# A change to a kernel

A Trainium2 kernel in raw Bass. Each change is traced through the code before it is run; then its result is given, and at the end why.

## The inputs

The reference program's inputs, by name, type and shape:

~~~text
x: float32 [32, 56, 56, 128]
L0_conv_norm1_g: float32 [128]
L0_conv_norm1_b: float32 [128]
L0_conv_qkv_w: float32 [384, 128]
L0_conv_qkv_b: float32 [384]
L0_conv_rel_pos_table: float32 [169, 16]
L0_conv_proj_w: float32 [128, 128]
L0_conv_proj_b: float32 [128]
L0_conv_norm2_g: float32 [128]
L0_conv_norm2_b: float32 [128]
L0_conv_fc1_w: float32 [512, 128]
L0_conv_fc1_b: float32 [512]
L0_conv_fc2_w: float32 [128, 512]
L0_conv_fc2_b: float32 [128]
~~~

## The kernel

This version passes the check below. Parts that the changes do not touch are left out, as marked.

~~~python
from contextlib import ExitStack
import numpy as np
import concourse.bass as bass
from concourse import mybir
F32 = mybir.dt.float32
F16 = mybir.dt.float16
ALU = mybir.AluOpType
ACT = mybir.ActivationFunctionType
AX_X = mybir.AxisListType.X
B, H, W, C = 32, 56, 56, 128
WS, SS = 7, 3
NH = 16
HD = C // NH
HID = 4 * C
CH = HID // C
NW = W // WS
WT = WS * WS
BT = NW * WT
TP = 2 * W
PAIRS_OF_IMAGES = B // 2
BANDS = H // WS
STEPS = BANDS * PAIRS_OF_IMAGES
EDGE = (BANDS - 1) * PAIRS_OF_IMAGES
HB = NH // 2
NG, NR = 4, 4
GQ, EQ = 4, 4
HP = 64
MAX_ROWS = 2 * WT
MASK_ROWS = MAX_ROWS + 2
BIAS_ROWS = MASK_ROWS + 8
KP = HP + WT
VC = 32
EPS = 1e-5
HALVES = ((0, 4), (4, 7))
W_SCALE = 64.0
LOW_SCALE = 2048.0
def swin_block_kernel(nc, x, wqT, wkT, wvT, wvpT, wpT, w1T, w2T, cols, rows, table_k, table_q, ident, eye,
                      mxq_fixed, own_rows, parts, classes_k, classes_q, spread, out):
    xr = x.rearrange("b h w c -> (b h) w c")
    outr = out.rearrange("b h w c -> (b h) w c")
    ctx = ExitStack()
    def sb(name, shape, dt=F32):
        return ctx.enter_context(nc.sbuf_tensor(name, shape, dt))
    def sem(name):
        return ctx.enter_context(nc.semaphore(name))
    with ctx:
        w_p = sb("w_p", [C, C])
        wq_hi, wq_lo, wk_hi, wk_lo, wv_hi, wv_lo = (
            sb(n, [C, C], F16) for n in ("wq_hi", "wq_lo", "wk_hi", "wk_lo", "wv_hi", "wv_lo"))
        w1_hi, w1_lo = (sb(n, [C, HID], F16) for n in ("w1_hi", "w1_lo"))
        w_2 = sb("w_2", [C, CH, C])
        col = sb("col", [C, 7 + CH])
        G1, B1, G2, B2, BQ, BK, BV, BF = range(8)
        proj_b = sb("proj_b", [TP, C])
        fc2_b = sb("fc2_b", [TP, C])
        idn = sb("idn", [C, C])
        eye_k = sb("eye_k", [C, 4, 2, HP], F16)
        own = sb("own", [C, 2])
        is_part = sb("is_part", [C, 2])
        bias = sb("bias", [C, 2, NW, HB * WT], F16)
        scrap = sb("scrap", [1, 1])
        half = sb("half", [TP, WS])
        x_in = sb("x_in", [TP, WS, C])
        st1, st2 = sb("st1", [TP, WS, 6]), sb("st2", [TP, WS, 6])
        mv1, mv2 = sb("mv1", [TP, WS, 2]), sb("mv2", [TP, WS, 2])
        ve1, ve2 = sb("ve1", [TP, WS]), sb("ve2", [TP, WS])
        rs1, rs2 = sb("rs1", [TP, WS]), sb("rs2", [TP, WS])
        mr1, mr2 = sb("mr1", [TP, WS]), sb("mr2", [TP, WS])
        nm1, nm2 = sb("nm1", [TP, WS]), sb("nm2", [TP, WS])
        z1, z2 = x_in, sb("z2", [TP, WS, C])
        yT_hi, yT_lo = ([sb(f"{n}{e}", [C, NW, 2, HP], F16) for e in range(2)] for n in ("yT_hi", "yT_lo"))
        q_hi, q_lo, k_hi, k_lo = (sb(n, [C, 2, BT], F16) for n in ("q_hi", "q_lo", "k_hi", "k_lo"))
        mx_q = [sb(f"mx_q{e}", [C, GQ, 2 * BT], F16) for e in range(2)]
        mx_k = sb("mx_k", [C, GQ, EQ, 2 * BT], F16)
        st_q = [sb(f"st_q{e}", [C, GQ, EQ, 2 * BT], F16) for e in range(2)]
        st_k = [sb(f"st_k{e}", [C, GQ, 2 * BT], F16) for e in range(2)]
        neg_max = sb("neg_max", [C, 2, NW, HB])
        neg_maxT = sb("neg_maxT", [C, 2, WT], F16)
        v_own = sb("v_own", [C, NW, NH, VC])
        probs = sb("probs", [C, 2, NH * WT])
        pv_sb = sb("pv_sb", [C, NG, BT])
        oT_raw = sb("oT_raw", [C, 2, BT])
        sums = sb("sums", [C, 2, WT])
        r_hi, r_lo = (sb(n, [C, 2, WT], F16) for n in ("r_hi", "r_lo"))
        r_rows = sb("r_rows", [2 * NH, NW, 2 * WT], F16)
        sel = sb("sel", [2 * NH, C], F16)
        oT = sb("oT", [C, WS, TP])
        yT = oT[:, :, :].rearrange("p i c -> p (i c)").rearrange("p (m w q) -> p m w q", m=2, w=NW)
# ... lines 89 to 95 left out
        part_hi, part_lo = (hid[:, 2, :].bitcast(F16).rearrange("p (a c) -> p a c", a=2)[:, a] for a in range(2))
        w_1, bv_wide = hid[:, 3, 0:HID], hid[:, 3, HID:HID + TP]
        w_q, w_k, w_v, w_vp = (oT_raw[:, k // 3, (k % 3) * C:(k % 3 + 1) * C] for k in range(4))
        strips_k, strips_q = (nc.dram_tensor(n, [WS, NH, (2 * WS - 1) * WS], F32, kind="Internal").ap()
                              for n in ("strips_k", "strips_q"))
        ps = ctx.enter_context(nc.psum_tensor("ps", [C, 8, 512], F32))
        def tokens_of(bank):
            return ps[:, bank:bank + 2, :].rearrange("p b (i c) -> p (b i) c", c=C)
        maxT_ps = ps[:, 7, 3 * C:4 * C]
# ... lines 105 to 123 left out
        N_MX, N_ST, N_NEG, N_O, N_SUM, N_RR = (16 * k for k in (5, 15, 4, 2, 2, 2))
        def v_place(im, b):
            rows_ = slice(HP * im, HP * im + WT)
            return v_own[rows_, 4 * b:4 * b + 4, :, :].rearrange("p w h (d s) -> p w h d s", s=4)[:, :, :, :, im]
        def v_made(im, b):
            rows_ = slice(HP * im, HP * im + WT)
            return ps[rows_, 6 + b, :].rearrange("p (w h d) -> p w h d", w=4, h=NH)
        def exists(n):
            return 0 <= n < STEPS
        def past(n, k):
            return n > k
        def loads(n, edge):
            return 64 * (n + 1) - 32 * EDGE if edge else 32 * (n + 1)
        def band_dmas(eng, dram, tile, n, edge, store, signal):
            for im in range(2):
                if edge:
                    base = (n - EDGE) * (2 * H) + im * H
                    pieces = ((base + H - WS + SS, 0, WS - SS), (base, WS - SS, SS))
                else:
                    base = (n % PAIRS_OF_IMAGES) * (2 * H) + (n // PAIRS_OF_IMAGES) * WS + SS + im * H
                    pieces = ((base, 0, WS),)
                for row, i0, k in pieces:
                    d = dram[bass.ds(row, k), :, :].rearrange("r w c -> w r c")
                    s = tile[W * im:W * im + W, i0:i0 + k, :]
                    eng.dma_start(d if store else s, s if store else d).then_inc(signal, 16)
        def turns(body):
            for t in range(-2, STEPS + 3):
                body(t, lambda n: n >= EDGE, lambda k: (t + k) % 2)
        N_W, N_CONST = 10, 7
        block = ctx.enter_context(nc.Block())
        @block.sync
        def _(sp):
# ... lines 156 to 163 left out
            sp.dma_start(w_2[:, :, :], w2T.rearrange("(a p) n -> p a n", p=C)).then_inc(s_w, 16)
            sp.dma_start(proj_b[:, :], rows[0:1, :].to_broadcast([TP, C])).then_inc(s_w, 16)
            sp.dma_start(fc2_b[:, :], rows[1:2, :].to_broadcast([TP, C])).then_inc(s_w, 16)
            sp.wait_ge(s_bd1, 16 * 2 * WS)
            sp.wait_ge(s_zero, 1)
            for i in range(WS):
                span = slice((WS - 1 - i) * WS, (WS - 1 - i) * WS + WT)
                for copy in range(2):
                    r = copy * WT + WS * i
                    sp.dma_start(bias_k[r:r + WS, :, :], strips_k[:, :, span]).then_inc(s_bd2, 16)
                r = 32 * (i // 3) + 1 + i % 3
                sp.dma_start(bias_q[r:r + 4 * WS:4, :, :], strips_q[:, :, span]).then_inc(s_bd2, 16)
            sp.dma_start(bias_k[MASK_ROWS:BIAS_ROWS, :, :], classes_q).then_inc(s_bd2, 16)
            r = 32 * (WS // 3) + 1 + WS % 3
            sp.dma_start(bias_q[r:r + 4 * 8:4, :, :], classes_k).then_inc(s_bd2, 16)
            def body(t, edge, odd):
# ... lines 180 to 188 left out
                    for im in range(2):
                        sp.dma_start(oT_raw[:, im, :], pv_sb[im:C:4, :, :]).then_inc(s_o_dma, 16)
                n = t + 2
                if exists(n) and n != 0:
                    sp.wait_ge(s_t1, n)
                    band_dmas(sp, xr, x_in, n, edge(n), False, s_x)
                n = t
                if exists(n):
                    sp.wait_ge(s_negT, n + 1)
                    for par in range(2):
                        for im in range(2):
                            row = MAX_ROWS + im
                            sp.dma_start(bias[row:row + 1, par, :, :].rearrange("p w c -> p (w c)"),
                                         neg_maxT[HP * par:HP * (par + 1), im, :]).then_inc(s_neg_dma, 16)
                n = t - 1
                if exists(n):
                    if past(n, 0):
                        sp.wait_ge(s_spread, n)
                    sp.wait_ge(s_r_lo, n + 1)
                    for k, r_part in enumerate((r_hi, r_lo)):
                        sp.dma_start(r_rows[NH * k:NH * (k + 1), :, :],
                                     r_part[:, :, :].rearrange("p m q -> p (m q)")).then_inc(s_rr_dma, 16)
                n = t + 1
                if exists(n):
                    if past(n, 0):
                        sp.wait_ge(s_rows, NW * n)
                    else:
                        sp.wait_ge(s_init, 2)
                        sp.wait_ge(s_initp, 1)
                    sp.wait_ge(s_hi, 4 * (n + 1))
                    sp.dma_start(mx_q[edge(n)][0:C:4, :, :],
                                 q_hi[:, :, :].rearrange("c m q -> c (m q)")).then_inc(s_mx_dma, 16)
                    for e in range(EQ):
                        sp.dma_start(mx_k[32 * e:32 * (e + 1):4, :, e, :],
                                     k_hi[32 * e:32 * (e + 1), :, :].rearrange("c m q -> c (m q)")
                                     ).then_inc(s_mx_dma, 16)
                    if past(n, 1):
                        sp.wait_ge(s_st, NW * (n - 1))
                    if past(n, 0):
                        sp.wait_ge(s_st_dma, N_ST * n)
                    sp.wait_ge(s_lo, 4 * (n + 1))
                    for term, (qq, kk) in enumerate(((q_hi, k_hi), (q_hi, k_lo), (q_lo, k_hi))):
                        sp.dma_start(st_k[odd(1)][term:C:4, :, :],
                                     kk[:, :, :].rearrange("c m q -> c (m q)")).then_inc(s_st_dma, 16)
                        for e in range(EQ):
                            sp.dma_start(st_q[odd(1)][32 * e + term:32 * (e + 1):4, :, e, :],
                                         qq[32 * e:32 * (e + 1), :, :].rearrange("c m q -> c (m q)")
                                         ).then_inc(s_st_dma, 16)
                n = t - 3
                if exists(n):
                    sp.wait_ge(s_fin, 2 * (n + 1))
                    band_dmas(sp, outr, y_out, n, edge(n), True, s_stored)
                n = t
                if exists(n):
                    if past(n, 0):
                        sp.wait_ge(s_x1, 2 * n)
                    band_dmas(sp, xr, x_res, n, edge(n), False, s_xres_dma)
            turns(body)
            sp.wait_ge(s_stored, loads(STEPS - 1, True))
        @block.gpsimd
        def _(pool):
            for dst, src in ((idn, ident), (own, own_rows), (is_part, parts), (sel, spread)):
                pool.dma_start(dst[:, :], src).then_inc(s_const, 16)
            pool.dma_start(eye_k[:, :, :, :], eye).then_inc(s_const, 16)
            for e in range(2):
                pool.dma_start(mx_q[e][:, :, :], mxq_fixed[e]).then_inc(s_const, 16)
            nc.gpsimd.memset(half[:, :], -0.5)
            for e in range(2):
                nc.gpsimd.memset(st_q[e][:, :, :, :], 0.0)
                nc.gpsimd.memset(yT_hi[e][:, :, :, :], 0.0)
                nc.gpsimd.memset(yT_lo[e][:, :, :, :], 0.0)
                last = nc.gpsimd.memset(st_k[e][:, :, :], 0.0)
            last.then_inc(s_initp, 1)
            def norm(n, s_mom, mv, ve, s_ve, rs, s_rs, mr, s_mr, nm, s_nm, src, z, s_free, s_z):
                pool.wait_ge(s_mom, n + 1)
                nc.gpsimd.tensor_scalar(ve[:, :], mv[:, :, 1], 1.0, EPS, ALU.mult, ALU.add).then_inc(s_ve, 1)
                pool.wait_ge(s_ve, n + 1)
                nc.gpsimd.tensor_tensor(rs[:, :], ve[:, :], half[:, :], ALU.pow).then_inc(s_rs, 1)
                pool.wait_ge(s_rs, n + 1)
                nc.gpsimd.tensor_tensor(mr[:, :], mv[:, :, 0], rs[:, :], ALU.mult).then_inc(s_mr, 1)
                pool.wait_ge(s_mr, n + 1)
                nc.gpsimd.tensor_scalar(nm[:, :], mr[:, :], -1.0, 0.0, ALU.mult, ALU.add).then_inc(s_nm, 1)
                pool.wait_ge(s_nm, n + 1)
                if past(n, 0):
                    pool.wait_ge(s_free, n)
                for i in range(WS):
                    last = nc.gpsimd.tensor_scalar(z[:, i, :], src[:, i, :], rs[:, i:i + 1], nm[:, i:i + 1],
                                                   ALU.mult, ALU.add)
                last.then_inc(s_z, 1)
            def body(t, edge, odd):
                n = t - 1
                if exists(n):
                    pool.wait_ge(s_rsum, n + 1)
                    if past(n, 0):
                        pool.wait_ge(s_rr_dma, N_RR * n)
                    nc.gpsimd.tensor_scalar(r_hi[:, :, :], sums[:, :, :], 1.0, 0.0,
                                            ALU.mult, ALU.add).then_inc(s_r_hi, 1)
                    pool.wait_ge(s_r_hi, n + 1)
                    nc.gpsimd.tensor_tensor(sums[:, :, :], sums[:, :, :], r_hi[:, :, :],
                                            ALU.subtract).then_inc(s_r_rest, 1)
                    pool.wait_ge(s_r_rest, n + 1)
                    nc.gpsimd.tensor_scalar(r_lo[:, :, :], sums[:, :, :], LOW_SCALE, 0.0,
                                            ALU.mult, ALU.add).then_inc(s_r_lo, 1)
                    if n == 0:
                        pool.wait_ge(s_w, 16 * N_W)
                        pool.wait_ge(s_init, 2)
                    pool.wait_ge(s_xres_dma, loads(n, edge(n)))
                    nc.gpsimd.tensor_tensor(x_res[:, :, :], x_res[:, :, :],
                                            proj_b[:, :].unsqueeze(1).to_broadcast([TP, WS, C]),
                                            ALU.add).then_inc(s_xres, 1)
                n = t - 2
                if exists(n):
                    if past(n, 0):
                        pool.wait_ge(s_fin, 2 * n)
                    nc.gpsimd.tensor_tensor(x1_b[:, :, :], x1[:, :, :],
                                            fc2_b[:, :].unsqueeze(1).to_broadcast([TP, WS, C]),
                                            ALU.add).then_inc(s_x1b, 1)
                n = t + 2
                if exists(n):
                    norm(n, s_ln1, mv1, ve1, s_ve1, rs1, s_rs1, mr1, s_mr1, nm1, s_nm1, x_in, z1, s_t1, s_z1)
                n = t - 1
                if exists(n):
                    norm(n, s_ln2, mv2, ve2, s_ve2, rs2, s_rs2, mr2, s_mr2, nm2, s_nm2, x1, z2, s_t2, s_z2)
            turns(body)
        @block.scalar
        def _(act):
            act.wait_ge(s_w, 16 * N_W)
            nc.scalar.mul(w_q, w_q, HD ** -0.5).then_inc(s_inita, 1)
            nc.scalar.mul(col[:, BQ:BQ + 1], col[:, BQ:BQ + 1], HD ** -0.5).then_inc(s_inita, 1)
            act.wait_ge(s_inita, 2)
            def load_table(function):
                nc.scalar.activation(scrap[:, :], col[0:1, 0:1], function)
            def exp_pair(n, w):
                if w >= 2 or past(n, 0):
                    act.wait_ge(s_pv, NW * n + w - 1)
                act.wait_ge(s_st, NW * n + w + 1)
                b = 2 + 2 * (w % 2)
                nc.scalar.activation(probs[0:KP, w % 2, :].rearrange("p (b c) -> p b c", b=2),
                                     ps[0:KP, b:b + 2, 0:HB * WT], ACT.Exp).then_inc(s_exp, 1)
            def copy_pv(n, w):
                act.wait_ge(s_pv, NW * n + w + 1)
                if w == 0 and past(n, 0):
                    act.wait_ge(s_o_dma, N_O * n)
                    act.wait_ge(s_sum_dma, N_SUM * n)
                nc.scalar.activation(pv_sb[:, :, w * WT:(w + 1) * WT],
                                     ps[:, 6 + w % 2, 0:NG * WT].rearrange("p (g q) -> p g q", g=NG),
                                     ACT.Copy).then_inc(s_pv_sb, 1)
            def gelu(n, m):
                c, (i0, i1) = m % CH, HALVES[m // CH]
                if m % CH == 0 and past(n, 0):
                    act.wait_ge(s_fc2, 2 * n - 1 + m // CH)
                act.wait_ge(s_fc1, 2 * CH * n + m + 1)
                nc.scalar.activation(hid[:, c, i0 * TP:i1 * TP], ps[:, 2 + m % 4, 0:(i1 - i0) * TP],
                                     ACT.Gelu, bias=col[:, BF + c:BF + c + 1], scale=1 / W_SCALE).then_inc(s_gelu, 1)
            def body(t, edge, odd):
                if exists(t - 1):
                    copy_pv(t - 1, NW - 1)
                n = t + 1
                if exists(n):
                    act.wait_ge(s_t1, n + 1)
                    if past(n, 0):
                        act.wait_ge(s_y_lo, n)
                    src = tokens_of(0)[:, 0:WS, 0:TP].rearrange("p i (m c) -> p i m c", m=2)
                    dst = yT[:, :, :, :].rearrange("p m w (i j) -> p m w i j", i=WS)
                    last_w = NW - 1
                    kept = WS - SS
                    def put(o, a):
                        return nc.scalar.activation(o, a, ACT.Copy)
                    for im in range(2):
                        put(dst[:, im, 0:last_w, :, :].rearrange("p w i j -> p i w j"),
                            src[:, :, im, SS:SS + last_w * WS].rearrange("p i (w j) -> p i w j", j=WS))
                    put(dst[:, :, last_w, :, 0:kept].rearrange("p m i j -> p i m j"),
                        src[:, :, :, W - kept:W])
                    put(dst[:, :, last_w, :, kept:WS].rearrange("p m i j -> p i m j"),
                        src[:, :, :, 0:SS]).then_inc(s_yT, 1)
                n = t - 2
                if exists(n):
                    act.wait_ge(s_t2, n + 1)
                    if past(n, 0):
                        act.wait_ge(s_fc1, 2 * CH * n)
                    for i0, i1 in HALVES:
                        nc.scalar.activation(h_hi[:, i0 * TP:i1 * TP].rearrange("p (i c) -> p i c", c=TP),
                                             tokens_of(2)[:, i0:i1, 0:TP], ACT.Copy).then_inc(s_h_hi, 1)
                n = t + 1
                if exists(n):
                    if past(n, 0):
                        act.wait_ge(s_mx_dma, N_MX * n)
                        act.wait_ge(s_st_dma, N_ST * n)
                    for j, (hi, bank, b) in enumerate(((k_hi, 0, BK), (k_hi, 1, BK), (q_hi, 4, BQ), (q_hi, 5, BQ))):
                        act.wait_ge(s_qk, 4 * n + j + 1)
                        nc.scalar.activation(hi[:, j % 2, :], ps[:, bank, 0:BT], ACT.Identity,
                                             bias=col[:, b:b + 1]).then_inc(s_hi, 1)
                if exists(t - 2):
                    load_table(ACT.Gelu)
                    for m in range(2 * CH):
                        gelu(t - 2, m)
                if exists(t):
                    load_table(ACT.Exp)
                n = t
                if exists(n):
                    if past(n, 0):
                        act.wait_ge(s_pv, NW * n)
                    else:
                        act.wait_ge(s_init, 2)
                    for b in range(2):
                        act.wait_ge(s_v, 2 * n + b + 1)
                        nc.scalar.activation(v_place(1, b), v_made(1, b), ACT.Copy).then_inc(s_vown_b, 1)
                if exists(t):
                    for w in range(NW):
                        exp_pair(t, w)
                        if w > 0:
                            copy_pv(t, w - 1)
            turns(body)
        @block.vector
        def _(dve):
            steps = [0]
            def then(ins):
                steps[0] += 1
                ins.then_inc(s_bt, 1)
                dve.wait_ge(s_bt, steps[0])
            def stats(src, st, rows_):
                for i in range(*rows_):
                    last = nc.vector.bn_stats(st[:, i, :], src[:, i, :])
                return last
            def aggregate(n, st, s_st_, mv, s_mv):
                dve.wait_ge(s_st_, n + 1)
                for i in range(WS):
                    last = nc.vector.bn_aggr(mv[:, i, :], st[:, i, :])
                last.then_inc(s_mv, 1)
            def norm1(n, edge):
                dve.wait_ge(s_x, loads(n, edge(n)))
                if past(n, 0):
                    dve.wait_ge(s_z1, n)
                stats(x_in, st1, (0, WS)).then_inc(s_st1, 1)
                aggregate(n, st1, s_st1, mv1, s_ln1)
            nc.vector.memset(hid[:, 0:2, :], 0.0).then_inc(s_zero, 1)
            norm1(0, lambda n: False)
            nc.vector.memset(bv_wide, 0.0)
            then(nc.vector.memset(v_own[:, :, :, :], 0.0))
            dve.wait_ge(s_const, 16 * N_CONST)
            dve.wait_ge(s_w, 16 * N_W)
            for im in range(2):
                nc.vector.tensor_copy(v_own[0:KP, :, :, 2 + im].rearrange("p w h -> p (w h)"),
                                      own[0:KP, im:im + 1].to_broadcast([KP, NW * NH]))
            dve.wait_ge(s_inita, 2)
            dve.wait_ge(s_w_split, 1)
            then(nc.vector.tensor_tensor(col[:, BQ:BQ + 3], col[:, BQ:BQ + 3], ps[:, 7, 3 * C:3 * C + 3], ALU.add))
            for ww, w_hi, w_lo in ((w_q, wq_hi, wq_lo), (w_k, wk_hi, wk_lo), (w_v, wv_hi, wv_lo)):
                then(nc.vector.tensor_scalar(ww, ww, col[:, G1:G1 + 1], None, ALU.mult))
                then(nc.vector.tensor_copy(w_hi[:, :], ww))
                then(nc.vector.tensor_tensor(w_lo[:, :], ww, w_hi[:, :], ALU.subtract))
            nc.vector.tensor_scalar(bv_wide, bv_wide, col[:, BV:BV + 1], None, ALU.add).then_inc(s_bv, 1)
            dve.wait_ge(s_bp_mm, 1)
            then(nc.vector.tensor_tensor(col[:, BF:BF + CH], col[:, BF:BF + CH], ps[:, 7, 2 * C:2 * C + CH], ALU.add))
            then(nc.vector.tensor_scalar(w_1, w_1, col[:, G2:G2 + 1], W_SCALE, ALU.mult, ALU.mult))
            then(nc.vector.tensor_copy(w1_hi[:, :], w_1))
            then(nc.vector.tensor_tensor(w1_lo[:, :], w_1, w1_hi[:, :], ALU.subtract))
            then(nc.vector.tensor_tensor(proj_b[:, :], proj_b[:, :], ps[0:TP, 6, 0:C], ALU.add))
            dve.wait_ge(s_bd2, 16 * (3 * WS + 2))
            flat_k = hid[:, 0, :]
            then(nc.vector.tensor_copy(part_hi, flat_k))
            then(nc.vector.tensor_tensor(part_lo, flat_k, part_hi, ALU.subtract))
            then(nc.vector.tensor_scalar(part_lo, part_lo, is_part[:, 1:2], None, ALU.mult))
            then(nc.vector.scalar_tensor_tensor(part_hi, part_hi, is_part[:, 0:1], part_lo, ALU.mult, ALU.add))
            nc.vector.tensor_copy(bias[:, :, :, :], part_hi.rearrange("p (b c) -> p b c", b=2).unsqueeze(2).to_broadcast(
                [C, 2, NW, HB * WT]))
            then(nc.vector.tensor_copy(mx_k[:, :, :, :].rearrange("p g e (u k) -> p (g e) u k", k=WT),
                                       bias_q.unsqueeze(2).to_broadcast([C, NH, 2 * NW, WT])))
            nc.vector.tensor_copy(part_lo[:, 0:1], own[:, 0:1]).then_inc(s_init, 2)
            def finish(n, p, edge):
                i0, i1 = HALVES[p]
                if p == 0:
                    dve.wait_ge(s_x1b, n + 1)
                    if past(n, 0):
                        dve.wait_ge(s_stored, loads(n - 1, edge(n) and edge(n - 1)))
                dve.wait_ge(s_fc2, 2 * n + p + 1)
                nc.vector.tensor_tensor(y_out[:, i0:i1, :], tokens_of(6)[0:TP, i0:i1, :], x1_b[:, i0:i1, :],
                                        ALU.add).then_inc(s_fin, 1)
            def row_maxima(n, w):
                dve.wait_ge(s_rows, NW * n + w + 1)
                if w == 0 and past(n, 0):
                    dve.wait_ge(s_maxT, n)
                nc.vector.tensor_reduce(
                    neg_max[0:KP, :, w, :],
                    ps[0:KP, 0:2, 0:HB * WT].rearrange("p b (h k) -> p b h k", k=WT),
                    AX_X, ALU.max, negate=True).then_inc(s_max, 1)
            def body(t, edge, odd):
                n = t
                if exists(n):
                    dve.wait_ge(s_maxT, n + 1)
                    if past(n, 0):
                        dve.wait_ge(s_neg_dma, N_NEG * n)
                    nc.vector.tensor_copy(neg_maxT[:, :, :],
                                          maxT_ps.rearrange("p (m q) -> p m q", m=2)[:, :, 0:WT]).then_inc(s_negT, 1)
                n = t - 1
                if exists(n):
# ... lines 485 to 487 left out
                if exists(n):
# ... lines 489 to 496 left out
                    dve.wait_ge(s_y_hi, n + 1)
                    nc.vector.tensor_tensor(low, flat, high, ALU.subtract).then_inc(s_y_lo, 1)
                n = t - 2
                if exists(n):
                    for p, (i0, i1) in enumerate(HALVES):
                        dve.wait_ge(s_h_hi, 2 * n + p + 1)
                        high, low = (v[:, i0 * TP:i1 * TP].rearrange("p (i c) -> p i c", c=TP)
                                     for v in (h_hi, h_lo))
                        nc.vector.tensor_tensor(low, tokens_of(2)[:, i0:i1, 0:TP], high,
                                                ALU.subtract).then_inc(s_h_lo, 1)
                n = t + 1
                if exists(n):
                    for j, (hi, lo, bank, b) in enumerate(((k_hi, k_lo, 0, BK), (k_hi, k_lo, 1, BK),
                                                           (q_hi, q_lo, 4, BQ), (q_hi, q_lo, 5, BQ))):
                        dve.wait_ge(s_hi, 4 * n + j + 1)
                        nc.vector.scalar_tensor_tensor(lo[:, j % 2, :], ps[:, bank, 0:BT], col[:, b:b + 1],
                                                       hi[:, j % 2, :], ALU.add, ALU.subtract).then_inc(s_lo, 1)
                if exists(t - 3):
                    finish(t - 3, 0, edge)
                n = t + 2
                if exists(n) and n != 0:
                    norm1(n, edge)
                if exists(t - 3):
                    finish(t - 3, 1, edge)
                n = t - 1
                if exists(n):
# ... lines 523 to 530 left out
                    def div(o, a_, r_):
                        return nc.vector.tensor_tensor(o, a_, r_, ALU.mult)
# ... lines 533 to 547 left out
                if exists(n):
# ... lines 549 to 551 left out
                    for p, (i0, i1) in enumerate(HALVES):
                        dve.wait_ge(s_proj, 2 * n + p + 1)
                        nc.vector.tensor_tensor(x1[:, i0:i1, :], tokens_of(0)[0:TP, i0:i1, :], x_res[:, i0:i1, :],
                                                ALU.add).then_inc(s_x1, 1)
                    dve.wait_ge(s_x1, 2 * (n + 1))
                n = t
# ... lines 558 to 573 left out
        def _(pe):
# ... lines 575 to 577 left out
            for c in range(CH):
                mm(ps[:, 7, 2 * C + c:2 * C + c + 1], w_1[:, c * C:(c + 1) * C], col[:, B2:B2 + 1],
                   start=True, stop=True)
            pe.wait_ge(s_inita, 2)
            for c, ww in enumerate((w_q, w_k, w_vp)):
                last = mm(ps[:, 7, 3 * C + c:3 * C + c + 1], ww, col[:, B1:B1 + 1], start=True, stop=True)
            last.then_inc(s_w_split, 1)
            pe.wait_ge(s_bv, 1)
            mm(ps[0:TP, 6, 0:C], bv_wide[:, :], w_p[:, :], start=True, stop=True).then_inc(s_bp_mm, 1)
            pe.wait_ge(s_inita, 2)
            pe.wait_ge(s_init, 2)
            def group(im, bank, g):
                return ps[HP * im:HP * im + WT, bank + g // 2, (g % 2) * EQ * WT:(g % 2 + 1) * EQ * WT].rearrange(
                    "p (e q) -> p e q", e=EQ)
            def max_logits(n, w, edge):
                if w == 0:
                    pe.wait_ge(s_mx_dma, N_MX * (n + 1))
                    if past(n, 1):
                        pe.wait_ge(s_x1, 2 * (n - 1))
                    else:
                        pe.wait_ge(s_lo, 4 * n + 2)
                else:
                    pe.wait_ge(s_max, NW * n + w)
                for g in range(GQ):
                    for im in range(2):
                        span = slice(im * BT + w * WT, im * BT + (w + 1) * WT)
                        last = mm(group(im, 0, g), mx_q[edge(n)][:, g, span], mx_k[:, g, :, span],
                                  start=True, stop=True)
                last.then_inc(s_rows, 1)
            def max_transposed(n):
                pe.wait_ge(s_max, NW * (n + 1))
                if past(n, 0):
                    pe.wait_ge(s_pv_sb, NW * n)
                nc.tensor.transpose(maxT_ps[:, 0:KP], neg_max[0:KP, :, :, :].rearrange("p b w h -> p (b w h)"),
                                    idn[0:KP, 0:KP]).then_inc(s_maxT, 1)
            def logits(n, w, edge, par):
                if w == 0:
                    pe.wait_ge(s_st_dma, N_ST * (n + 1))
                    pe.wait_ge(s_neg_dma, N_NEG * (n + 1))
                    if past(n, 1):
                        pe.wait_ge(s_gelu, 2 * CH * (n - 1) - 2)
                    elif n == 1:
                        pe.wait_ge(s_exp, NW - 1)
                elif w == 1:
                    if past(n, 1):
                        pe.wait_ge(s_gelu, 2 * CH * (n - 1))
                    else:
                        pe.wait_ge(s_lo, 4 * (n + 2))
                else:
                    pe.wait_ge(s_exp, NW * n + w - 1)
                kind = 2 * edge(n) + (w == NW - 1)
                bank = 2 + 2 * (w % 2)
                for b in range(2):
                    for im in range(2):
                        mm(ps[HP * im:HP * (im + 1), bank + b, 0:HB * WT], eye_k[0:BIAS_ROWS, kind, im, :],
                           bias[0:BIAS_ROWS, b, w, :], start=True, stop=False)
                    for g in (2 * b, 2 * b + 1):
                        for im in range(2):
                            span = slice(im * BT + w * WT, im * BT + (w + 1) * WT)
                            last = mm(group(im, bank, g), st_k[par][:, g, span], st_q[par][:, g, :, span],
                                      start=False, stop=(g % 2 == 1))
                last.then_inc(s_st, 1)
            def pv(n, w):
                pe.wait_ge(s_exp, NW * n + w + 1)
                if w < 2:
                    pe.wait_ge(s_vown, 2 * n + w + 1)
                    pe.wait_ge(s_vown_b, 2 * n + w + 1)
                else:
                    pe.wait_ge(s_pv_sb, NW * n + w - 1)
                for h in range(NH):
                    g, r = h // NR, h % NR
                    last = mm(ps[32 * r:32 * r + VC, 6 + w % 2, g * WT:(g + 1) * WT],
                              v_own[0:KP, w, h, :], probs[0:KP, w % 2, h * WT:(h + 1) * WT], start=True, stop=True)
                last.then_inc(s_pv, 1)
            def fc1(n, m):
                c, (i0, i1) = m % CH, HALVES[m // CH]
                if m < 2:
                    pe.wait_ge(s_h_lo, 2 * n + m + 1)
                if m in (2, 3) and exists(n + 3):
                    pe.wait_ge(s_lo, 4 * (n + 3) + m + 1)
                if m >= 4:
                    pe.wait_ge(s_gelu, 2 * CH * n + m - 3)
                for k, (ww, hh) in enumerate(((w1_hi, h_hi), (w1_hi, h_lo), (w1_lo, h_hi))):
                    last = mm(ps[:, 2 + m % 4, 0:(i1 - i0) * TP], ww[:, c * C:(c + 1) * C], hh[:, i0 * TP:i1 * TP],
                              start=(k == 0), stop=(k == 2))
                last.then_inc(s_fc1, 1)
            def fc2(n, i0, i1):
                for p, (first, end) in enumerate(HALVES):
# ... lines 666 to 673 left out
                for i in range(i0, i1):
# ... lines 675 to 677 left out
                    if i + 1 in (HALVES[0][1], HALVES[1][1]):
                        last.then_inc(s_fc2, 1)
            def body(t, edge, odd):
                if exists(t - 1):
                    pv(t - 1, NW - 1)
# ... lines 683 to 685 left out
                if exists(n):
# ... lines 687 to 689 left out
                    for i in range(WS):
                        last = nc.tensor.transpose(tokens_of(0)[:, i, 0:TP], z1[:, i, :], idn[0:TP, 0:TP])
                    last.then_inc(s_t1, 1)
                if exists(t):
                    max_transposed(t)
                n = t - 2
                if exists(n):
# ... lines 697 to 699 left out
                    for i in range(WS):
                        last = nc.tensor.transpose(tokens_of(2)[:, i, 0:TP], z2[:, i, :], idn[0:TP, 0:TP])
                    last.then_inc(s_t2, 1)
                if exists(t - 3):
                    fc2(t - 3, 2, 4)
                n = t + 1
                if exists(n):
                    pe.wait_ge(s_y_hi, n + 1)
                    high, low = ([y[odd(1)][:, :, im, 0:WT] for im in range(2)] for y in (yT_hi, yT_lo))
                    for w_hi, w_lo, bank in ((wk_hi, wk_lo, 0), (wq_hi, wq_lo, 4)):
# ... lines 710 to 714 left out
                        for im in range(2):
                            mm(ps[:, bank + im, 0:BT], w_hi[:, :], low[im], start=False, stop=True).then_inc(s_qk, 1)
                if exists(t - 2):
                    for m in range(4):
# ... lines 719 to 722 left out
                if exists(n):
                    pe.wait_ge(s_rr_dma, N_RR * (n + 1))
                    if exists(t + 1):
                        pe.wait_ge(s_lo, 4 * (t + 1) + 2)
                    elif not exists(t):
                        pe.wait_ge(s_x1, 2 * n)
                    for b in range(2):
                        last = mm(tokens_of(0)[:, 4 * b:4 * b + 4, 0:2 * WT], sel[:, :], r_rows[:, 4 * b:4 * b + 4, :],
                                  start=True, stop=True)
                    last.then_inc(s_spread, 1)
                if exists(t - 2):
                    for m in range(4, 2 * CH):
                        fc1(t - 2, m)
                n = t
                if exists(n):
                    pe.wait_ge(s_negT, n + 1)
                    for b in range(2):
# ... lines 740 to 743 left out
                        for w in range(4 * b, 4 * b + 4):
                            for part, (yy, ww) in enumerate(((yT_hi, wv_hi), (yT_lo, wv_hi), (yT_hi, wv_lo))):
                                last = mm(ps[:, 6 + b, (w % 4) * C:(w % 4 + 1) * C],
                                          yy[odd(0)][:, w, :, :].rearrange("p m q -> p (m q)"), ww[:, :],
                                          start=(part == 0), stop=(part == 2))
                        last.then_inc(s_v, 1)
                n = t - 1
                if exists(n):
                    pe.wait_ge(s_oT, n + 1)
                    for i0, i1 in HALVES:
                        for i in range(i0, i1):
                            last = mm(tokens_of(0)[0:TP, i, :], oT[:, i, :], w_p[:, :], start=True, stop=True)
                        last.then_inc(s_proj, 1)
                for w in range(NW):
                    if exists(t):
# ... lines 759 to 764 left out
def kernel(**inputs):
# ... lines 766 to 770 left out
    qw, kw, vw = p["qkv_w"][0:C], p["qkv_w"][C:2 * C], p["qkv_w"][2 * C:3 * C]
    qb, kb, vb = p["qkv_b"][0:C], p["qkv_b"][C:2 * C], p["qkv_b"][2 * C:3 * C]
    table = p["rel_pos_table"].T
    i, j = np.divmod(np.arange(WT), WS)
    right, below = (i_ >= WS - SS for i_ in (j, i))
    classes = np.stack([~right, right, ~below, below, ~right & ~below, ~right & below, right & ~below, right & below])
    apart = np.where(classes, np.float32(0.0), np.float32(-100.0))
    of_kind = (slice(0, 0), slice(0, 2), slice(2, 4), slice(4, 8))
    place = lambda i, j: (8 * (i // 3) + j) * 4 + 1 + i % 3
    mxq_fixed = np.zeros((2, C, GQ, 2, NW, WT), np.float16)
    mxq_fixed[:, place(i, j)] = np.eye(WT, dtype=np.float16)[None, :, None, None, None, :]
    eye = np.zeros((C, 4, 2, HP), np.float16)
    eye[0:2 * WT, :, :, 0:WT] = np.tile(np.eye(WT, dtype=np.float16), (2, 1))[:, None, None, :]
    for im in range(2):
        eye[MAX_ROWS + im, :, im, 0:WT] = 1
    for kind, c in enumerate(of_kind):
        w = NW - 1 if kind % 2 else slice(0, NW - 1)
        for r in range(c.start, c.stop):
            mxq_fixed[kind // 2, place(WS, r), :, :, w, :] = classes[r]
            eye[MASK_ROWS + r, kind, :, 0:WT] = apart[r]
    parts = np.zeros((C, 2), np.float32)
    parts[:, 0] = 1
    parts[WT:2 * WT] = (0, 1)
    own_rows = np.zeros((C, 2), np.float32)
    own_rows[0:WT, 0] = 1
    own_rows[HP:HP + WT, 1] = 1
    spread = np.zeros((2, NR, NG, NR, HD, NG), np.float16)
    for r in range(NR):
        for g in range(NG):
# ... lines 800 to 817 left out
    aps = [nc.dram_tensor(f"in_{k}", list(v.shape), mybir.dt.from_np(v.dtype), kind="ExternalInput").ap()
           for k, v in arrays.items()]
    out = nc.dram_tensor("out_y", [B, H, W, C], F32, kind="ExternalOutput").ap()
# ... lines 821 to 824 left out
~~~

## The check

Each version is built for the chip and then run in the instruction-level simulator with its race detector on. The run must end, and the outputs must be finite and agree with the reference within bounds. A version can fail by a data race, a semaphore race, a deadlock, NaN or inf, wrong values, a read of memory that it has not written, or a refusal by the build. The simulator fills memory that was never written with NaN and refuses most reads of bytes that still belong to an earlier tile.

## Change 1, to the kernel above

~~~diff
--- before.py
+++ after.py
@@ -25,8 +25,8 @@
 NG, NR = 4, 4
 GQ, EQ = 4, 4
 HP = 64
-MAX_ROWS = 2 * WT
-MASK_ROWS = MAX_ROWS + 2
+MAX_ROW = 3
+MASK_ROWS = 2 * WT
 BIAS_ROWS = MASK_ROWS + 8
 KP = HP + WT
 VC = 32
@@ -57,7 +57,7 @@
         eye_k = sb("eye_k", [C, 4, 2, HP], F16)
         own = sb("own", [C, 2])
         is_part = sb("is_part", [C, 2])
-        bias = sb("bias", [C, 2, NW, HB * WT], F16)
+        bias = sb("bias", [C, 2, HB * WT], F16)
         scrap = sb("scrap", [1, 1])
         half = sb("half", [TP, WS])
         x_in = sb("x_in", [TP, WS, C])
@@ -69,12 +69,12 @@
         nm1, nm2 = sb("nm1", [TP, WS]), sb("nm2", [TP, WS])
         z1, z2 = x_in, sb("z2", [TP, WS, C])
         yT_hi, yT_lo = ([sb(f"{n}{e}", [C, NW, 2, HP], F16) for e in range(2)] for n in ("yT_hi", "yT_lo"))
-        q_hi, q_lo, k_hi, k_lo = (sb(n, [C, 2, BT], F16) for n in ("q_hi", "q_lo", "k_hi", "k_lo"))
+        q_hi, q_lo, k_hi, k_lo = (sb(n, [C, NW, 2, WT], F16) for n in ("q_hi", "q_lo", "k_hi", "k_lo"))
         mx_q = [sb(f"mx_q{e}", [C, GQ, 2 * BT], F16) for e in range(2)]
         mx_k = sb("mx_k", [C, GQ, EQ, 2 * BT], F16)
-        st_q = [sb(f"st_q{e}", [C, GQ, EQ, 2 * BT], F16) for e in range(2)]
+        st_q = [sb(f"st_q{e}", [C, EQ, GQ, 2 * BT], F16) for e in range(2)]
         st_k = [sb(f"st_k{e}", [C, GQ, 2 * BT], F16) for e in range(2)]
-        neg_max = sb("neg_max", [C, 2, NW, HB])
+        neg_max = sb("neg_max", [C, EQ, NG, NW])
         neg_maxT = sb("neg_maxT", [C, 2, WT], F16)
         v_own = sb("v_own", [C, NW, NH, VC])
         probs = sb("probs", [C, 2, NH * WT])
@@ -195,11 +195,10 @@
                 n = t
                 if exists(n):
                     sp.wait_ge(s_negT, n + 1)
-                    for par in range(2):
-                        for im in range(2):
-                            row = MAX_ROWS + im
-                            sp.dma_start(bias[row:row + 1, par, :, :].rearrange("p w c -> p (w c)"),
-                                         neg_maxT[HP * par:HP * (par + 1), im, :]).then_inc(s_neg_dma, 16)
+                    for e in range(EQ):
+                        row = 32 * e + MAX_ROW
+                        sp.dma_start(st_q[odd(0)][row:row + 1, e, :, :].rearrange("p g c -> p (g c)"),
+                                     neg_maxT[32 * e:32 * (e + 1), :, :]).then_inc(s_neg_dma, 16)
                 n = t - 1
                 if exists(n):
                     if past(n, 0):
@@ -217,10 +216,10 @@
                         sp.wait_ge(s_initp, 1)
                     sp.wait_ge(s_hi, 4 * (n + 1))
                     sp.dma_start(mx_q[edge(n)][0:C:4, :, :],
-                                 q_hi[:, :, :].rearrange("c m q -> c (m q)")).then_inc(s_mx_dma, 16)
+                                 q_hi[:, :, :, :].rearrange("c w m q -> c (w m q)")).then_inc(s_mx_dma, 16)
                     for e in range(EQ):
                         sp.dma_start(mx_k[32 * e:32 * (e + 1):4, :, e, :],
-                                     k_hi[32 * e:32 * (e + 1), :, :].rearrange("c m q -> c (m q)")
+                                     k_hi[32 * e:32 * (e + 1), :, :, :].rearrange("c w m q -> c (w m q)")
                                      ).then_inc(s_mx_dma, 16)
                     if past(n, 1):
                         sp.wait_ge(s_st, NW * (n - 1))
@@ -229,10 +228,10 @@
                     sp.wait_ge(s_lo, 4 * (n + 1))
                     for term, (qq, kk) in enumerate(((q_hi, k_hi), (q_hi, k_lo), (q_lo, k_hi))):
                         sp.dma_start(st_k[odd(1)][term:C:4, :, :],
-                                     kk[:, :, :].rearrange("c m q -> c (m q)")).then_inc(s_st_dma, 16)
+                                     kk[:, :, :, :].rearrange("c w m q -> c (w m q)")).then_inc(s_st_dma, 16)
                         for e in range(EQ):
-                            sp.dma_start(st_q[odd(1)][32 * e + term:32 * (e + 1):4, :, e, :],
-                                         qq[32 * e:32 * (e + 1), :, :].rearrange("c m q -> c (m q)")
+                            sp.dma_start(st_q[odd(1)][32 * e + term:32 * (e + 1):4, e, :, :],
+                                         qq[32 * e:32 * (e + 1), :, :, :].rearrange("c w m q -> c (w m q)")
                                          ).then_inc(s_st_dma, 16)
                 n = t - 3
                 if exists(n):
@@ -257,7 +256,7 @@
                 nc.gpsimd.memset(st_q[e][:, :, :, :], 0.0)
                 nc.gpsimd.memset(yT_hi[e][:, :, :, :], 0.0)
                 nc.gpsimd.memset(yT_lo[e][:, :, :, :], 0.0)
-                last = nc.gpsimd.memset(st_k[e][:, :, :], 0.0)
+                last = nc.gpsimd.memset(st_k[e][:, :, :], 1.0)
             last.then_inc(s_initp, 1)
             def norm(n, s_mom, mv, ve, s_ve, rs, s_rs, mr, s_mr, nm, s_nm, src, z, s_free, s_z):
                 pool.wait_ge(s_mom, n + 1)
@@ -376,7 +375,7 @@
                         act.wait_ge(s_st_dma, N_ST * n)
                     for j, (hi, bank, b) in enumerate(((k_hi, 0, BK), (k_hi, 1, BK), (q_hi, 4, BQ), (q_hi, 5, BQ))):
                         act.wait_ge(s_qk, 4 * n + j + 1)
-                        nc.scalar.activation(hi[:, j % 2, :], ps[:, bank, 0:BT], ACT.Identity,
+                        nc.scalar.activation(hi[:, :, j % 2, :], ps[:, bank, 0:BT].rearrange("p (w q) -> p w q", w=NW), ACT.Identity,
                                              bias=col[:, b:b + 1]).then_inc(s_hi, 1)
                 if exists(t - 2):
                     load_table(ACT.Gelu)
@@ -450,8 +449,7 @@
             then(nc.vector.tensor_tensor(part_lo, flat_k, part_hi, ALU.subtract))
             then(nc.vector.tensor_scalar(part_lo, part_lo, is_part[:, 1:2], None, ALU.mult))
             then(nc.vector.scalar_tensor_tensor(part_hi, part_hi, is_part[:, 0:1], part_lo, ALU.mult, ALU.add))
-            nc.vector.tensor_copy(bias[:, :, :, :], part_hi.rearrange("p (b c) -> p b c", b=2).unsqueeze(2).to_broadcast(
-                [C, 2, NW, HB * WT]))
+            nc.vector.tensor_copy(bias[:, :, :].rearrange("p b c -> p (b c)"), part_hi)
             then(nc.vector.tensor_copy(mx_k[:, :, :, :].rearrange("p g e (u k) -> p (g e) u k", k=WT),
                                        bias_q.unsqueeze(2).to_broadcast([C, NH, 2 * NW, WT])))
             nc.vector.tensor_copy(part_lo[:, 0:1], own[:, 0:1]).then_inc(s_init, 2)
@@ -469,8 +467,9 @@
                 if w == 0 and past(n, 0):
                     dve.wait_ge(s_maxT, n)
                 nc.vector.tensor_reduce(
-                    neg_max[0:KP, :, w, :],
-                    ps[0:KP, 0:2, 0:HB * WT].rearrange("p b (h k) -> p b h k", k=WT),
+                    neg_max[0:KP, :, :, w].rearrange("p e g -> p g e"),
+                    ps[0:KP, 0:2, :].rearrange("p b (g c) -> p (b g) c", g=2)[:, :, 0:EQ * WT].rearrange(
+                        "p g (e k) -> p g e k", k=WT),
                     AX_X, ALU.max, negate=True).then_inc(s_max, 1)
             def body(t, edge, odd):
                 n = t
@@ -509,8 +508,9 @@
                     for j, (hi, lo, bank, b) in enumerate(((k_hi, k_lo, 0, BK), (k_hi, k_lo, 1, BK),
                                                            (q_hi, q_lo, 4, BQ), (q_hi, q_lo, 5, BQ))):
                         dve.wait_ge(s_hi, 4 * n + j + 1)
-                        nc.vector.scalar_tensor_tensor(lo[:, j % 2, :], ps[:, bank, 0:BT], col[:, b:b + 1],
-                                                       hi[:, j % 2, :], ALU.add, ALU.subtract).then_inc(s_lo, 1)
+                        nc.vector.scalar_tensor_tensor(lo[:, :, j % 2, :], ps[:, bank, 0:BT].rearrange("p (w q) -> p w q", w=NW),
+                                                       col[:, b:b + 1], hi[:, :, j % 2, :],
+                                                       ALU.add, ALU.subtract).then_inc(s_lo, 1)
                 if exists(t - 3):
                     finish(t - 3, 0, edge)
                 n = t + 2
@@ -586,9 +586,9 @@
             mm(ps[0:TP, 6, 0:C], bv_wide[:, :], w_p[:, :], start=True, stop=True).then_inc(s_bp_mm, 1)
             pe.wait_ge(s_inita, 2)
             pe.wait_ge(s_init, 2)
-            def group(im, bank, g):
-                return ps[HP * im:HP * im + WT, bank + g // 2, (g % 2) * EQ * WT:(g % 2 + 1) * EQ * WT].rearrange(
-                    "p (e q) -> p e q", e=EQ)
+            def group(im, bank, g, step):
+                first = (g % 2) * step
+                return ps[HP * im:HP * im + WT, bank + g // 2, first:first + EQ * WT].rearrange("p (e q) -> p e q", e=EQ)
             def max_logits(n, w, edge):
                 if w == 0:
                     pe.wait_ge(s_mx_dma, N_MX * (n + 1))
@@ -600,15 +600,15 @@
                     pe.wait_ge(s_max, NW * n + w)
                 for g in range(GQ):
                     for im in range(2):
-                        span = slice(im * BT + w * WT, im * BT + (w + 1) * WT)
-                        last = mm(group(im, 0, g), mx_q[edge(n)][:, g, span], mx_k[:, g, :, span],
+                        span = slice((2 * w + im) * WT, (2 * w + im + 1) * WT)
+                        last = mm(group(im, 0, g, 256), mx_q[edge(n)][:, g, span], mx_k[:, g, :, span],
                                   start=True, stop=True)
                 last.then_inc(s_rows, 1)
             def max_transposed(n):
                 pe.wait_ge(s_max, NW * (n + 1))
                 if past(n, 0):
                     pe.wait_ge(s_pv_sb, NW * n)
-                nc.tensor.transpose(maxT_ps[:, 0:KP], neg_max[0:KP, :, :, :].rearrange("p b w h -> p (b w h)"),
+                nc.tensor.transpose(maxT_ps[:, 0:KP], neg_max[0:KP, :, :, :].rearrange("p e g w -> p (e g w)"),
                                     idn[0:KP, 0:KP]).then_inc(s_maxT, 1)
             def logits(n, w, edge, par):
                 if w == 0:
@@ -630,11 +630,11 @@
                 for b in range(2):
                     for im in range(2):
                         mm(ps[HP * im:HP * (im + 1), bank + b, 0:HB * WT], eye_k[0:BIAS_ROWS, kind, im, :],
-                           bias[0:BIAS_ROWS, b, w, :], start=True, stop=False)
+                           bias[0:BIAS_ROWS, b, :], start=True, stop=False)
                     for g in (2 * b, 2 * b + 1):
                         for im in range(2):
-                            span = slice(im * BT + w * WT, im * BT + (w + 1) * WT)
-                            last = mm(group(im, bank, g), st_k[par][:, g, span], st_q[par][:, g, :, span],
+                            span = slice((2 * w + im) * WT, (2 * w + im + 1) * WT)
+                            last = mm(group(im, bank, g, EQ * WT), st_k[par][:, g, span], st_q[par][:, :, g, span],
                                       start=False, stop=(g % 2 == 1))
                 last.then_inc(s_st, 1)
             def pv(n, w):
@@ -777,16 +777,14 @@
     apart = np.where(classes, np.float32(0.0), np.float32(-100.0))
     of_kind = (slice(0, 0), slice(0, 2), slice(2, 4), slice(4, 8))
     place = lambda i, j: (8 * (i // 3) + j) * 4 + 1 + i % 3
-    mxq_fixed = np.zeros((2, C, GQ, 2, NW, WT), np.float16)
+    mxq_fixed = np.zeros((2, C, GQ, NW, 2, WT), np.float16)
     mxq_fixed[:, place(i, j)] = np.eye(WT, dtype=np.float16)[None, :, None, None, None, :]
     eye = np.zeros((C, 4, 2, HP), np.float16)
     eye[0:2 * WT, :, :, 0:WT] = np.tile(np.eye(WT, dtype=np.float16), (2, 1))[:, None, None, :]
-    for im in range(2):
-        eye[MAX_ROWS + im, :, im, 0:WT] = 1
     for kind, c in enumerate(of_kind):
         w = NW - 1 if kind % 2 else slice(0, NW - 1)
         for r in range(c.start, c.stop):
-            mxq_fixed[kind // 2, place(WS, r), :, :, w, :] = classes[r]
+            mxq_fixed[kind // 2, place(WS, r), :, w, :, :] = classes[r]
             eye[MASK_ROWS + r, kind, :, 0:WT] = apart[r]
     parts = np.zeros((C, 2), np.float32)
     parts[:, 0] = 1
~~~

### Trace

1. The diff in order.
   - Constants: `MAX_ROW = 3`, `MASK_ROWS = 98`, so `BIAS_ROWS = 106`.
   - `bias` loses its window axis and becomes [128, 2, 392].
   - `q_hi/q_lo/k_hi/k_lo` become [C, NW, 2, WT]. `st_q` becomes e-major. `neg_max` becomes [C, EQ, NG, NW].
   - sync: the `s_neg_dma` copies go to `st_q` rows 3, 35, 67, 99. The `mx_*`/`st_*` copies flatten `c (w m q)`.
   - pool: `st_k` is filled with 1.0.
   - scalar and vector: the hi and lo writes use a [8, 49] view. The `bias` copy is flat.
   - vector: `row_maxima` reads banks 0 and 1 in four groups 256 columns apart.
   - tensor: `group` takes `step`, 256 for max logits and 196 for logits. The spans become `(2*w+im)*WT`.
   - host: `mxq_fixed` axes are swapped and the max rows of `eye` are removed.

2. Does the new maximum row reach the right product? The copy writes `st_q[odd(0)][row:row + 1, e, :, :]`, 4·784 = 3136 elements, from `neg_maxT[32 * e:32 * (e + 1), :, :]`, 32·2·49 = 3136. Partition of `neg_maxT` is 32e + 8g + w, because the transpose flattens `p (e g w)`, and each partition holds (im, q). The destination order is g, w, m, q. These agree, and the span for w=3, im=1 starts at 7·49 = 343 in both.

3. Which stationary value multiplies it? `st_k` is 1.0 everywhere, and the copies `st_k[odd(1)][term:C:4, :, :]` for term 0, 1, 2 replace all rows but 3 mod 4. Row 32e+3 contributes 1.0 times the negated maximum, in slot e only. The other rows 3 mod 4 of `st_q` stay at the memset zero, so their ones add nothing. The output partition is the key and the free index the query, so a per-query term along the moving side is right.

4. Do the `s_neg_dma` copies race with data copies or readers of `st_q`? Step n's data go in at t=n-1 with `odd(1)`, giving n%2, and the maxima at t=n with `odd(0)`, also n%2. Rows differ (0 to 2 against 3 mod 4). The buffer's last reader is `logits(n-2)`. At t=n-1 the same sync queue has already passed `sp.wait_ge(s_st, NW * (n - 1))`, which means all logits through n-2 are done. For n=0 the memsets are covered by `s_initp`. Four copies give 64, matching `N_NEG`, and `logits` waits `N_NEG * (n + 1)`. No race here.

5. Bias and masks. `bias[0:BIAS_ROWS, b, :]` is 106 rows of 392, in head order b·8 + (g%2)·4 + e, which matches `group(..., EQ * WT)`. `classes_q` fills rows 98 to 105, and `eye[MASK_ROWS + r]` uses the same rows. `part_hi` has 784 fp16 columns: `hid[:, 2, :]` is 7·112 = 784 fp32, or 1568 fp16, halved. The shapes agree. Dropping the per-window copies saves space.

6. q and k layout. The bank holds (w, q) for each im; `rearrange("p (w q) -> p w q", w=NW)` into `hi[:, :, j % 2, :]` is [128, 8, 49] on both sides. `mxq_fixed` has the (w, m) order to match. The `mx_k` bias rows are constant over u, so the swap leaves them unchanged.

7. Now `row_maxima`. The input is `ps[0:KP, 0:2, :]` split to [113, 4, 256], cut to columns 0:196, then (g, e, k). So in each of banks 0 and 1 it reads columns 0-195 and 256-451, on partitions 0 to 112. The output view [113, 4, 4] in (g, e) order matches. `group(im, 0, g, 256)` writes the same columns, ending at 256+196 = 452, inside a 512-column bank.

8. But `group` writes only partitions 0-48 and 64-112. Who wrote partitions 49-63 of those columns before the first reduction? Before the change the read was columns 0-391 of both banks. The q/k products write `ps[:, bank + im, 0:BT]` with bank 0, on all 128 partitions, columns 0-391. That covered the gap exactly.

9. Columns 392-451 are new to the read. Bank 0: the `z1` transposes write `tokens_of(0)[:, i, 0:TP]`, and slot i=3 is columns 384-495 on all partitions, so bank 0 is covered.

10. Bank 1: the slots are i=4, 5, 6 at columns 0-111, 128-239 and 256-367. Slot 7, columns 384-511, is not touched, because `for i in range(WS)` stops at 6. The q/k product reaches column 391. So columns 392-451, partitions 49-63 of bank 1 have no writer among these.

11. Could another instruction write slot 7 earlier? The spread product does write `tokens_of(0)[:, 4 * b:4 * b + 4, 0:2 * WT]`, and b=1 includes slot 7, columns 384-481, all 128 partitions. It runs for n = t-1, first at t=1. The projection writes i=0 to 6 only, from t=1. The printed set-up products go to banks 6 and 7; gelu, fc1 and logits use banks 2 to 5, fc2's result and pv banks 6 and 7. No printed vector or scalar instruction writes bank 1, and per the Trainium skill's PSUM page GpSimd and DMA cannot. Lines 575-577 and the left-out body lines are not seen; nothing printed suggests a fill there.

12. When is the first such read? `maxT_ps` for step 0 is built at t=0 from `s_max` at 8, and the vector engine waits `s_maxT` at the head of t=0, so the reductions of step 0 come before any spread product, whose `r_rows` depend on step 0's own attention. By dependency alone, the first `row_maxima(0, 0)` reads 15 partitions × 60 columns of bank 1 that nothing has written. `logits` does not share this gap: its `eye_k[..., im, :]` product writes 64 rows.

13. What follows the read? Those cells hold NaN. The affected `neg_max` rows 49-63 (g=3, e=3: offsets 147-195 of the group, columns 403-451, all of them unwritten there) become NaN. They then enter the transpose against `idn`; `neg_maxT` keeps only 0:WT of each half, so whether the NaN spreads depends on how the transpose treats NaN times zero. The read itself comes first.

14. Weighing. Routing, ordering, counts and masks hold up. The read of unwritten PSUM in step 0 is met on every schedule, ahead of anything derived from it. The forecast is a refusal for reading never-written memory, with NaN on the way as the nearest alternative label; a hidden early fill of bank 1 would be the only escape.

Verdict before the run: it reads memory that it has not written, or goes out of bounds (chance of passing: 10 in 100).

### Result

The version read memory that it had not written, or went out of bounds.

~~~text
RuntimeError: Attempt to read data for psum tensor ps (id: 1) accessed memory that's partially uninitialized
~~~

## Trying a fix

Steps 8 to 12 found this fault: the message's partly uninitialized `ps` matches the first `row_maxima(0, 0)` reading bank 1, columns 392-451, partitions 49-63. Slot 7 needs finite data before that; one set-up memset supplies it without altering the groups.

~~~diff
--- before.py
+++ after.py
@@ -425,4 +425,5 @@
             nc.vector.memset(bv_wide, 0.0)
             then(nc.vector.memset(v_own[:, :, :, :], 0.0))
+            then(nc.vector.memset(tokens_of(0)[:, WS, :], 0.0))
             dve.wait_ge(s_const, 16 * N_CONST)
             dve.wait_ge(s_w, 16 * N_W)
~~~

The memset covers columns 384-511 of bank 1 on all partitions. `then` waits for it, and the tensor engine starts its turns only after `s_init`, so no printed product overlaps it. Later leftovers there are finite spread results. `s_bt` counts the extra increment through `steps`. The gap in the data then closes; what remains is a second fault hidden by the early stop, in the new maximum row or its numerics, which the trace and a recount make unlikely. Chance of passing: 88 in 100.

The patched version passed the check.

The run confirms that defining slot 7 of bank 1 removes the refused read, and no second fault showed; the patched version was not run on a chip. The patch cures the fault and keeps all of the change. It gives up one more vector memset and its wait in the set-up. Clearing only columns 392-451 of that bank at the same place would also define the missing cells.

## Why change 1 failed

The deciding rule is the check's own, shown by the message: a vector reduction's read may not touch memory that nothing has written, padding partitions included.

What protected these lines before the change was the match of two extents. The old reduction read `0:HB * WT` of each bank, and the q/k products write exactly those columns on all partitions.

Chip harm is unclear: rows 49-63 are dropped by `[:, :, 0:WT]`, but the Trainium skill's PSUM page says that data persist from earlier kernels, and whether a leftover NaN would spread through the fp32 transpose is not settled (not run).

The trace in hindsight. The cause was reached as well as the result. Steps 8 to 12 decided it, and their numbers hold when recounted.

Step 11 rested partly on left-out lines, where an earlier fill of bank 1 could have stood; the result settles that none covered the whole read. Step 13 left open whether NaN spreads through the transpose. The failing run stopped at the read and the patched version has no such NaN, so that remains open. No second fault was named, and the patched version passed without one.

To carry over. When a PSUM read is re-spaced, recount every cell it covers, padding partitions included, against the writes that come before the first read. Cells that other products happened to fill may stop short of the new columns.
